# A change to a kernel

A Trainium2 kernel in raw Bass. Each change is traced through the code before it is run; then its result is given, and at the end why.

## The inputs

From the reference program:

~~~python
kernel_name = 'mk_gps_d1_gnn_r8_b7d7e5'
~~~

The reference program's inputs, by name, type and shape:

~~~text
x: float32 [6250, 512]
src: int32 [100000]
dst: int32 [100000]
L0_gnn_W: float32 [512, 512]
L0_gnn_b: float32 [512]
L0_mix_qkv_weight: float32 [1536, 512]
L0_mix_proj_weight: float32 [512, 512]
L0_mix_proj_bias: float32 [512]
L0_ffn_Wg: float32 [512, 8]
L0_ffn_W1: float32 [8, 512, 256]
L0_ffn_W2: float32 [8, 256, 512]
~~~

## The kernel

This version passes the check below. Parts that the changes do not touch are left out, as marked.

~~~python
from contextlib import ExitStack
import concourse.bass as bass
from concourse import mybir
F32 = mybir.dt.float32
F32R = mybir.dt.float32r
F16 = mybir.dt.float16
BF16 = mybir.dt.bfloat16
I32 = mybir.dt.int32
U32 = mybir.dt.uint32
ALU = mybir.AluOpType
ACT = mybir.ActivationFunctionType
AX_X = mybir.AxisListType.X
P = 128
N, D = 6250, 512
E = 100000
H, DH = 16, 32
NEXP, FF = 8, 256
C = D // P
# ... lines 19 to 25 stand in the diff
ROWT = 8
ER = ET // ROWT
EFULL = E // (ROWT * P)
EREST = E - EFULL * ROWT * P
PAD_DST = 8191
XPARTS = 7
EARLY = NT * 2 // 7
NWB = 3 * D // P
PAIRS = 2 * NT * P // (2 * P) + NEXP
CHUNK = 7
AHEAD = 4
REGION = 2 ** 13
LOWEST = -3.0e38
LN_EPS = 1e-5
# ... lines 40 to 46 stand in the diff
        body(2 * j, 0, j)
        body(2 * j + 1, 1, j)
    body(NT - 1, 0, NT // 2)
def some_node_tiles(eng, body, first, end):
    with eng.Fori(first, end) as j:
        body(2 * j, 0, j)
        body(2 * j + 1, 1, j)
def tile_pairs(eng, body):
    assert NT % 8 == 1
    with eng.Fori(0, NT // 8) as j:
        for b in range(4):
            body(4 * j + b, 2, b)
    body(NT // 2, 1, 0)
def node_tiles_ahead(eng, start, finish):
    start(0, 0)
    with eng.Fori(0, NT // 2) as j:
# ... lines 63 to 67 left out
def staggered(eng, *stages):
# ... lines 69 to 74 left out
    assert NT % 4 == 1 and most <= 4
    for t in range(-most, 0):
        run(t, t % 4)
    with eng.Fori(0, turns // 4) as j:
# ... lines 79 to 82 left out
def rows_of(t):
    return LAST if isinstance(t, int) and t == NT - 1 else P
def turn(pe, out, rows, ident, chunks=C):
# ... lines 86 to 88 left out
def product(pe, out, left, right, chunks=C, ready=None):
    for c in range(chunks):
        if ready:
            ready(c)
        for a, b in ((1, 0), (0, 1), (0, 0)):
            last = pe.matmul(out, left[a][:, c, :], right[b][:, c, :],
                             start=c == 0 and a == 1, stop=c == chunks - 1 and a + b == 0)
    return last
def mix(nc, sb_in, ps_in, sem, turns, settle, acc, stats, k_sum, kv, ident, ones, dinv_down, x, q_rows, x2_rows,
        w_gnn, b_gnn, w_proj, b_proj):
    scope = ExitStack()
    with scope:
        sb, ps = sb_in(scope), ps_in(scope)
        proj_rows = sb("proj_rows", [P, C, D], F32)
        proj_t = sb("proj_t", [P, C, D], F32)
        gnn_raw = sb("gnn_raw", [P, C, D], F32)
        gnn_w = [sb(f"gnn_w_{n}", [P, C, D], F32R) for n in ("hi", "lo")]
        mixer = [sb(f"mixer_{n}", [P, C, D], F32R) for n in ("hi", "lo")]
        kv_heads = sb("kv_heads", [P, C, P], F32)
# ... lines 108 to 113 left out
        q_t = [[sb(f"q_t{b}{n}", [P, C, P], F32R) for n in ("hi", "lo")] for b in (0, 1)]
        a_t = [[sb(f"a_t{b}{n}", [P, C, P], F32R) for n in ("hi", "lo")] for b in (0, 1)]
# ... lines 116 to 126 left out
        x_loaded = [sem(f"x_loaded_c{b}") for b in range(4)]
# ... lines 128 to 132 left out
        g_set, x2_stored, stats_set = sem("g_set"), sem("x2_stored"), sem("stats_set_c")
        with nc.Block() as block:
            @block.sync
            def _(sp):
                sp.dma_start(proj_rows[:, :, :], w_proj.rearrange("(r p) d -> p r d", p=P)).then_inc(proj_loaded, 16)
                sp.dma_start(gnn_raw[:, :, :], w_gnn.rearrange("(c p) d -> p c d", p=P)).then_inc(gnn_loaded, 16)
                for rows, bias in ((b_gnn_rows, b_gnn), (b_proj_rows, b_proj)):
                    sp.dma_start(rows[:, :], bias.rearrange("(a d) -> a d", a=1).broadcast_to([P, D])
                                 ).then_inc(biases_loaded, 16)
                sp.wait_ge(proj_turned, C)
                sp.wait_ge(mixer_summed, C)
# ... lines 144 to 146 left out
                def load_x(t, b):
                    sp.wait_ge(x2_set, t + 1)
                    r = rows_of(t)
                    sp.dma_start(x_rows[b][0:r, :], x[bass.ds(t * P, r), :]).then_inc(x_loaded[b], 16)
                def store(t, b):
                    sp.wait_ge(x2_set, t + 5)
                    sp.dma_start(x2_rows[bass.ds(t * P, P), :], acc[:, t, :]).then_inc(x2_stored, 16)
# ... lines 154 to 156 left out
            def _(pool):
# ... lines 158 to 161 left out
                def times_k(t, b):
                    pool.wait_ge(q_loaded[b], (t - b) * 4 + 16)
                    pool.wait_ge(den_step, 3 * t + 1)
                    settle(pool)
                    pool.tensor_tensor(qk[b % 2][:, :], q[b][:, :], k_all[:, :], ALU.mult).then_inc(qk_set, 1)
                def add_bias(t, b):
                    pool.wait_ge(x_loaded[b], (t - b) * 4 + 16)
                    pool.tensor_tensor(x_rows[b][:, :], x_rows[b][:, :], b_proj_rows[:, :], ALU.add
                                       ).then_inc(x_biased, 1)
                def add_up(t, b):
                    pool.wait_ge(g_set, t + 2)
                    settle(pool)
                    pool.tensor_tensor(acc[:, t, :], x_rows[b][:, :], g[b % 2][:, :], ALU.add).then_inc(x2_set, 1)
                staggered(pool, (3, times_k), (2, add_bias), (0, add_up))
            @block.tensor
            def _(pe):
                pe.matmul(ps_a[:, :], ones[:, :], k_sum[:, :], start=True, stop=True).then_inc(k_all_summed, 1)
                pe.wait_ge(proj_loaded, 16)
                for r in range(C):
# ... lines 181 to 183 left out
                pe.wait_ge(proj_copied, C)
                for c in range(C):
# ... lines 186 to 189 left out
                pe.wait_ge(mixer_lo_set, C)
# ... lines 191 to 206 left out
            def _(act):
                act.wait_ge(gnn_loaded, 16)
                act.copy(gnn_w[0][:, :, :], gnn_raw[:, :, :]).then_inc(gnn_hi_set, 1)
                for c in range(C):
# ... lines 211 to 216 left out
                def scale_sum(t, b):
                    act.activation(a_rows[:, :], acc[:, t, :], ACT.Copy, scale=dinv_down[:, bass.ds(t, 1)]
# ... lines 219 to 221 left out
            def _(dve):
# ... lines 223 to 228 left out
                for c in range(C):
# ... lines 230 to 233 left out
                for r in range(C):
                    dve.wait_ge(proj_turned, r + 1)
                    dve.tensor_copy(proj_t[:, :, r * P:(r + 1) * P], ps_q[:, :].rearrange("p (c o) -> p c o", c=C)
# ... lines 237 to 240 left out
                for c in range(C):
# ... lines 242 to 251 left out
                def divide(t, b):
# ... lines 253 to 260 left out
                    dve.tensor_tensor(q[b][:, :].rearrange("p (h d) -> p h d", h=H),
                                      q[b][:, :].rearrange("p (h d) -> p h d", h=H),
                                      den_inv[:, :].rearrange("p (h a) -> p h a", a=1).broadcast_to([P, H, DH]),
# ... lines 264 to 274 left out
                def moments(t, b):
                    dve.wait_ge(x2_set, t + 5)
                    settle(dve)
                    dve.bn_stats(stats[:, t, :], acc[:, t, :]).then_inc(stats_set, 1)
                staggered(dve, (2, low_parts), (3, divide), (0, moments), (1, add_products))
                dve.wait_ge(stats_set, NT)
def route(nc, sb_in, keep, ps_in, sem, turns, settle, acc, stats, ident, w_gate, w1, w2, sorted_rows):
    place = keep("place", [P, NT, 2], I32)
    top_w = keep("top_w", [P, 2, NT], F32)
    bounds = keep("bounds", [1, NEXP + 1], I32)
    pair_row = keep("pair_row", [1, PAIRS + 2], I32)
    rest_count = keep("rest_count", [1, 1], I32)
    zeros = keep("zero_rows", [P, D], F32)
    raw = [[keep(f"w{m}_raw{b}", [P, k, n], F32) for b in (0, 1)] for m, k, n in ((1, C, FF), (2, FF // P, D))]
    scope = ExitStack()
    with scope:
        sb, ps = sb_in(scope), ps_in(scope)
        gate = sb("gate", [P, C, NEXP], F32)
# ... lines 293 to 296 left out
        xn_t = [sb(f"xn_t_d{n}", [P, C, P], F32) for n in range(CHUNK)]
# ... lines 298 to 313 left out
        pairs_i, pairs_j = sb("pairs_i", e8, I32), sb("pairs_j", e8, I32)
# ... lines 315 to 321 left out
        zero_from = sb("zero_from", [1, NEXP], I32)
# ... lines 323 to 335 left out
        with nc.Block() as block:
            @block.sync
            def _(sp):
# ... lines 339 to 345 left out
                settle(sp)
                for e in range(NEXP):
                    row = sp.value_load(zero_from[0:1, e:e + 1], min_val=0, max_val=NEXP * REGION - 2 * P)
                    sp.dma_start(sorted_rows[bass.ds(row, 2 * P), :].rearrange("(t p) d -> p t d", p=P),
                                 zeros[:, :].rearrange("p (a d) -> p a d", a=1).broadcast_to([P, 2, D])
# ... lines 351 to 353 left out
            def _(pool):
                pool.memset(zeros[:, :], 0.0).then_inc(const_set, 1)
# ... lines 356 to 370 left out
                for t in range(NT):
# ... lines 372 to 374 left out
                    for n in (0, 1):
                        pool.indirect_dma_start(sorted_rows, bass.IndirectOffsetOnAxis(place[:, t, n:n + 1], 0),
                                                acc[:, t, :], None).then_inc(scattered, 16)
                pool.wait_ge(scattered, 16 * 2 * NT)
            @block.tensor
            def _(pe):
# ... lines 381 to 386 left out
                def finish(t, n):
                    pe.wait_ge(x_copied, t + 3)
                    for c in range(C):
                        last = pe.matmul(ps_logits[n // 4][0:NEXP, n % 4 * P:(n % 4 + 1) * P], gate[:, c, :],
                                         xn_t[n][:, c, :], start=c == 0, stop=c == C - 1)
# ... lines 392 to 401 left out
                def turn_logits(k):
                    pe.wait_ge(logits_t_set, 2 * k + 4)
                    pe.wait_ge(logits_copied, k + 1)
                    settle(pe)
# ... lines 406 to 409 left out
                def count_picks(k):
                    pe.wait_ge(picked_set, k + 1)
                    pe.wait_ge(counted, k + 1)
                    for n in range(CHUNK):
                        left = picked_before[:, :] if n == 0 else picked[:, n - 1, :]
                        pe.matmul(ps_rank[:, n * NEXP:CHUNK * NEXP], ones_b[:, :],
                                  left.rearrange("p (a e) -> p a e", a=1).broadcast_to([P, CHUNK - n, NEXP]),
# ... lines 417 to 420 left out
                with pe.Fori(1, NT // CHUNK) as k:
# ... lines 422 to 428 left out
            def _(act):
                act.sem_inc(x_copied, 2)
                act.sem_inc(acc_set, CHUNK)
                with act.Fori(0, NT // CHUNK) as k:
                    for n, b in enumerate(bank_of):
# ... lines 434 to 437 left out
                        act.copy(acc[:, t, :], xn[n][:, :]).then_inc(acc_set, 1)
                        if n in (3, CHUNK - 1):
                            act.wait_ge(gated, t + CHUNK + 1)
                            act.wait_ge(logits_turned, k + 1)
                            settle(act)
# ... lines 443 to 448 left out
            def _(dve):
# ... lines 450 to 458 left out
                even, odd = stats[:, :, 1], stats[:, :, 4]
                moment(dve.tensor_tensor(half_a[:, :], even, odd, ALU.add))
                moment(dve.tensor_tensor(half_b[:, :], even, odd, ALU.subtract))
                moment(dve.tensor_tensor(half_c[:, :], stats[:, :, 2], stats[:, :, 5], ALU.add))
# ... lines 463 to 470 left out
                def normalise(k, n):
                    t = k * CHUNK + n
                    dve.wait_ge(acc_set, t + 1)
                    dve.tensor_scalar(xn[n][:, :], acc[:, t, :], mean[:, bass.ds(t, 1)], rstd[:, bass.ds(t, 1)],
                                      ALU.subtract, ALU.mult).then_inc(xn_set, 1)
                def wide(x, n=CHUNK):
                    if x.shape[1] == n:
                        return x.rearrange("p (t a) -> p t a", a=1).broadcast_to([P, n, NEXP])
                    return x.rearrange("p (a e) -> p a e", a=1).broadcast_to([P, n, NEXP])
                def run(k, steps, before, in_chunk):
# ... lines 481 to 483 left out
                    settle(dve)
                def pick(values, top, number, one_hot):
                    return [
# ... lines 487 to 490 left out
                        lambda: dve.tensor_tensor(one_hot[:, :, :], wide(falling[:, :]), wide(number[:, :]), ALU.is_equal)]
# ... lines 492 to 502 left out
                def picks(k):
# ... lines 504 to 511 left out
                    for to, one_hot in zip(all_picks, (first, second)):
                        dve.tensor_copy(to[:, these, :], one_hot[:, :, :])
# ... lines 514 to 528 left out
                with dve.Fori(1, NT // CHUNK - 1) as k:
# ... lines 530 to 569 left out
                step(dve.tensor_tensor(reached[:, :, :], real_pair[:, :].rearrange("p (g a) -> p g a", a=1).broadcast_to(wide_pairs),
                                       ends[0:1, 0:NEXP - 1].rearrange("p (a e) -> p a e", a=1).broadcast_to(wide_pairs),
                                       ALU.is_ge))
                step(dve.tensor_tensor(reached_steps[:, :, :], reached[:, :, :], shift_steps[:, :].rearrange(
                    "p (a e) -> p a e", a=1).broadcast_to(wide_pairs), ALU.mult))
# ... lines 575 to 578 left out
                for n, one_hot in enumerate(all_picks):
                    step(dve.tensor_tensor(all_mark[:, :, :], one_hot[:, :, :], wide(shift[:, :], NT), ALU.mult))
# ... lines 581 to 588 left out
    return place, top_w, bounds, pair_row, rest_count, zeros, raw
def experts(nc, sb_in, ps_in, sem, turns, settle, ident, x2_rows, sorted_rows, expert_rows, place, top_w,
            bounds, pair_row, rest_count, zeros, raw, w1, w2, out):
    scope = ExitStack()
    with scope:
        sb, ps = sb_in(scope), ps_in(scope)
        FC = FF // P
        w1_t, w2_t = ([[sb(f"w{m}_{b}{part}", [P, k, n], F32R) for part in ("hi", "lo")] for b in (0, 1)]
                      for m, k, n in ((1, C, FF), (2, FC, D)))
        rows = sb("rows", [P, 2, D], F32)
        x_t = [sb(f"x_t{m}", [P, C, 2 * P], F32R) for m in ("hi", "lo")]
# ... lines 600 to 602 left out
        place_now = [sb(f"place_now{b}", [P, 4, 2], I32) for b in (0, 1)]
# ... lines 604 to 621 left out
        with nc.Block() as block:
            @block.sync
            def _(sp):
# ... lines 625 to 630 left out
                with sp.Fori(count, PAIRS + 1) as pair:
                    sp.dma_start(expert_rows[bass.ds(pair * 2 * P, 2 * P), :].rearrange("(t p) d -> p t d", p=P),
                                 zeros[:, :].rearrange("p (a d) -> p a d", a=1).broadcast_to([P, 2, D])
# ... lines 634 to 636 left out
                def load_and_store(g):
                    sp.wait_ge(x_turned, 2 * g + 4)
                    settle(sp)
# ... lines 640 to 644 left out
                with sp.Fori(0, NT) as g:
                    load_and_store(g)
                    sp.dma_start(x2[:, g, :], x2_rows[bass.ds(g * P, P), :]).then_inc(x2_loaded, 16)
                with sp.Fori(NT, count) as g:
                    load_and_store(g)
                sp.wait_ge(rows_loaded, pairs_of(sp) * 16 + 32)
                settle(sp)
            @block.gpsimd
            def _(pool):
# ... lines 654 to 658 left out
                def split(e, b):
# ... lines 660 to 662 left out
                    settle(pool)
# ... lines 664 to 666 left out
                    settle(pool)
# ... lines 668 to 671 left out
                    settle(pool)
# ... lines 673 to 676 left out
                with pool.Fori(1, NEXP // 2 - 1) as j:
# ... lines 678 to 683 left out
                settle(pool)
                pool.wait_ge(rest_zeroed, pool.value_load(rest_count[0:1, 0:1], min_val=16, max_val=16 * PAIRS))
                settle(pool)
                def copy_places(t, b, tiles=4):
                    pool.wait_ge(combined, t + 1)
                    settle(pool)
                    pool.tensor_copy(place_now[b][:, 0:tiles, :], place[:, bass.ds(t, tiles), :]).then_inc(place_copied, 1)
                def choose(t, n):
                    pool.wait_ge(combined, t + 1)
                    settle(pool)
# ... lines 694 to 696 left out
                with pool.Fori(0, NT // 8) as j:
# ... lines 698 to 706 left out
            def _(pe):
# ... lines 708 to 722 left out
                with pe.Fori(0, NEXP // 2) as j:
                    for b in (0, 1):
                        e = 2 * j + b
                        pe.wait_ge(weights_split, 4 * e + 4)
                        settle(pe)
                        first = pe.value_load(bounds[0:1, bass.ds(e, 1)], min_val=0, max_val=PAIRS - 1)
                        end = pe.value_load(bounds[0:1, bass.ds(e + 1, 1)], min_val=1, max_val=PAIRS)
                        with pe.Fori(first, end) as g:
# ... lines 731 to 734 left out
            def _(act):
# ... lines 736 to 738 left out
                def high_x(g, n):
                    act.wait_ge(x_turned, 2 * g + n + 1)
                    act.copy(x_t[0][:, :, n * P:(n + 1) * P], ps_x[n][:, :].rearrange("p (c r) -> p c r", c=C)
# ... lines 742 to 744 left out
                with act.Fori(0, pairs_of(act)) as g:
# ... lines 746 to 762 left out
            def _(dve):
# ... lines 764 to 766 left out
                def low_x(g, n):
                    dve.wait_ge(x_hi_set, 2 * g + n + 1)
                    these = slice(n * P, (n + 1) * P)
                    dve.tensor_tensor(x_t[1][:, :, these], ps_x[n][:, :].rearrange("p (c r) -> p c r", c=C),
# ... lines 771 to 777 left out
                with dve.Fori(0, pairs_of(dve)) as g:
# ... lines 779 to 795 left out
                with dve.Fori(0, NT // 4) as j:
# ... lines 797 to 799 left out
def build(nc, x, src, dst, w_gnn, b_gnn, w_qkv, w_proj, b_proj, w_gate, w1, w2, out, stop=4):
# ... lines 801 to 805 left out
    window_rows = nc.dram_tensor("window_rows", [2 * NG], I32, kind="Internal").ap()
    everything = ExitStack()
    with everything:
        def sem(name):
            return everything.enter_context(nc.semaphore(name))
        def sb_in(scope):
            return lambda name, shape, dt: scope.enter_context(nc.sbuf_tensor(name, shape, dt))
        def ps_in(scope):
            return lambda name, shape: scope.enter_context(nc.psum_tensor(name, shape, F32))
        keep = sb_in(everything)
        ident = keep("ident", [P, P], F32)
        ones = keep("ones", [P, P], F32)
        mean = keep("mean", [P, NT], F32)
        rstd = keep("rstd", [P, NT], F32)
        dinv_down = keep("dinv_down", [P, NT], F32)
# ... lines 821 to 827 stand in the diff
        edge_scope = ExitStack()
        sb = sb_in(edge_scope)
        src_col = sb("src_col", [P, ET], I32)
        dst_col = sb("dst_col", [P, ET], F32)
        windows = sb("windows", [1, 2, NG], I32)
        tile_start = sb("tile_start", [P, NT], F32)
        iota = sb("iota", [P, P], BF16)
        w_t = [sb(f"w_qkv_t{n}", [P, C, 3 * D], F32R) for n in ("hi", "lo")]
        scope = ExitStack()
        with scope:
# ... lines 838 to 847 stand in the diff
            dst_in_tile = sb("dst_in_tile", [P, ET], BF16)
            number = sb("number", [P, P, BATCH], BF16)
            one_hot_lo = [r[:, :].bitcast(BF16).rearrange("p (n e) -> p n e", e=BATCH) for r in edge_rows]
            one_hot_hi = [sb(f"one_hot_hi{b}", [P, NT, BATCH], BF16) for b in (0, 1)]
            zeros = sb("zeros_b", [P, P], BF16)
            degree = sb("degree", [P, NT], F32)
            dinv_up = sb("dinv_up", [P, NT], F32)
            w_plain = [sb(f"w_plain{b}", [P, C, P], F32) for b in (0, 1)]
            stats = sb("stats", [P, NT, 6], F32)
            dinv, row_scale, var_eps, mean_sum, mean_gap, square_sum, gap_square, square_mean, minus_half = (
                sb(n, [P, NT], F32) for n in ("dinv", "row_scale", "var_eps", "mean_sum", "mean_gap",
                                              "square_sum", "gap_square", "square_mean", "minus_half"))
            parts = [r[:, :].bitcast(F16).rearrange("p (t a d) -> p t a d", t=2, a=2)
                     for r in edge_rows_f + edge_rows]
            w_rows = [sb(f"w_rows{b}", [P, D], F32) for b in (0, 1)]
            turned = [ps(f"turned{b}", [P, 512]) for b in (0, 1)]
            ps_deg = ps("ps_deg", [P, 512])
            per = NT // XPARTS
# ... lines 866 to 872 stand in the diff
            edges_turned = sem("edges_turned")
            edges_copied = sem("edges_copied")
            w_turned, w_copied, w_hi_set, w_lo_set = (sem(n) for n in ("w_turned", "w_copied", "w_hi_set", "w_lo_set"))
            one_hots_built = [sem(f"one_hots_built{b}") for b in (0, 1)]
            one_hots_used = sem("one_hots_used")
            degrees_summed, degree_set, roots_set = sem("degrees_summed"), sem("degree_set"), sem("roots_set")
            stats_set, moment_step, var_set = sem("stats_set"), sem("moment_step"), sem("var_set")
            acc_set, hi_part_set, lo_part_set = sem("acc_set"), sem("hi_part_set"), sem("lo_part_set")
            parts_stored = [sem(f"parts_stored{b}") for b in range(4)]
            turns = sem("turns")
            def settle(eng):
                eng.sem_inc(turns, 1)
            with nc.Block() as block:
                @block.sync
                def _(sp):
                    sp.wait_ge(edges_padded, 2)
                    for rows, col, loaded in zip(edge_rows, (src, dst), edges_loaded):
                        full = EFULL * ROWT * P
                        sp.dma_start(rows[0:EFULL, :], col[0:full].rearrange("(r e) -> r e", e=ROWT * P)
                                     ).then_inc(loaded, 16)
                        sp.dma_start(rows[EFULL:EFULL + 1, 0:EREST],
                                     col[full:E].rearrange("(r e) -> r e", r=1)).then_inc(loaded, 16)
                    sp.wait_ge(tail_zeroed, 1)
                    for n in range(XPARTS):
# ... lines 897 to 904 stand in the diff
                            sp.dma_start(w_rows[b][:, :], w_qkv[bass.ds((2 * j + b) * P, P), :]
# ... lines 906 to 912 stand in the diff
                                 ).then_inc(windows_loaded, 16)
                    def store_parts(u, tiles, b):
                        sp.wait_ge(lo_part_set, u + 1)
                        sp.dma_start(table[bass.ds(2 * u * P, tiles * P), :].rearrange("(t p) d -> p t d", p=P),
                                     parts[b][:, 0:tiles, :, :].rearrange("p t a d -> p t (a d)")
                                     ).then_inc(parts_stored[b], 16)
                    tile_pairs(sp, store_parts)
                    sp.wait_ge(windows_loaded, 16)
                    for b in range(4):
                        sp.wait_ge(parts_stored[b], 16 * (NT // 8 + 1 + (b == 0)))
                @block.gpsimd
                def _(pool):
# ... lines 925 to 928 left out
                    pool.memset(zeros[:, :], 0.0).then_inc(consts_set, 1)
# ... lines 930 to 938 left out
                    pool.affine_select(out=real_row[:, :], in_=ones[:, 0:1], compare_op=ALU.is_gt, fill=0.0,
                                       base=LAST, pattern=[[0, 1]], channel_multiplier=-1).then_inc(consts_set, 1)
                    pool.memset(minus_half[:, :], -0.5).then_inc(consts_set, 1)
                    pool.wait_ge(consts_set, 7)
                    with pool.Fori(0, NWB // 2) as j:
                        for b in (0, 1):
                            cols = bass.ds((2 * j + b) * P, P)
                            pool.wait_ge(w_hi_set, 2 * j + b + 1)
                            settle(pool)
# ... lines 948 to 954 left out
                def _(pe):
# ... lines 956 to 959 left out
                    for k in (0, 1):
                        pe.wait_ge(edge_step, k + 1)
                        for b in range(ROWT):
                            pe.wait_ge(edges_copied, n + 1)
                            pe.transpose(turned[n % 2][:, 0:ER], edge_rows_f[k][0:ER, b * P:(b + 1) * P],
                                         ident[0:ER, 0:ER]).then_inc(edges_turned, 1)
                            n += 1
                    pe.wait_ge(edges_copied, n + 2)
                    pe.matmul(ps_deg[:, 0:NT], zeros[:, :], zeros[:, 0:NT], start=True, stop=False,
# ... lines 969 to 976 left out
                    with pe.Fori(0, NWB // 2) as j:
# ... lines 978 to 983 left out
                    pe.matmul(ps_deg[:, 0:NT], zeros[:, :], zeros[:, 0:NT], start=False, stop=True,
                              skip_group_check=True).then_inc(degrees_summed, 1)
                @block.scalar
                def _(act):
# ... lines 988 to 990 left out
                    with act.Fori(0, NWB // 2) as j:
                        for b in (0, 1):
# ... lines 993 to 997 left out
                            settle(act)
                            act.copy(w_t[0][:, :, bass.ds((2 * j + b) * P, P)], w_plain[b][:, :, :]).then_inc(w_hi_set, 1)
                    def high_part(u, tiles, b):
                        act.wait_ge(acc_set, 2 * u + tiles)
                        act.wait_ge(parts_stored[b], (u - b) * 4 + 16)
                        settle(act)
                        act.copy(parts[b][:, 0:tiles, 0, :], acc[:, bass.ds(2 * u, tiles), :]).then_inc(hi_part_set, 1)
                    tile_pairs(act, high_part)
                @block.vector
                def _(dve):
                    dve.memset(acc[P - DH:P, NT - 1, :], 0.0).then_inc(tail_zeroed, 1)
                    dve.sem_inc(edges_copied, 2)
                    steps = 0
                    def step(ins):
                        nonlocal steps
                        ins.then_inc(edge_step, 1)
                        steps += 1
                    def after_steps():
                        dve.wait_ge(edge_step, steps)
                    for k in (0, 1):
# ... lines 1018 to 1024 stand in the diff
                    step(dve.tensor_copy(w_ends_i[0:ER], w_ends[0:ER]))
                    after_steps()
                    step(dve.tensor_single_scalar(w_tile_i[0:ER], w_ends_i[0:ER], 7, ALU.arith_shift_right))
                    after_steps()
                    step(dve.tensor_scalar(w_clamped[0:ER, 0, :], w_tile_i[0:ER, 0, :], NT - 1, None, ALU.min))
                    step(dve.tensor_scalar(w_clamped[0:ER, 1, :], w_tile_i[0:ER, 1, :], NT - 1, 1,
                                           ALU.min, ALU.add))
                    assert steps == 8
                    n = 0
                    for k in (0, 1):
                        col = (src_col, dst_col)[k]
                        for b in range(ROWT):
                            dve.wait_ge(edges_turned, n + 1)
                            dve.tensor_copy(col[:, b:ET:ROWT], turned[n % 2][:, 0:ER]).then_inc(edges_copied, 1)
# ... lines 1039 to 1043 left out
                    after_steps()
                    step(dve.tensor_copy(dst_tile[:, :], hi_i[:, :]))
                    after_steps()
                    step(dve.scalar_tensor_tensor(dst_in_tile[:, :], dst_tile[:, :], -float(P), dst_col[:, :],
                                                  ALU.mult, ALU.add))
                    after_steps()
                    dve.wait_ge(number_set, 1)
                    def one_hots(t, b, j):
                        dve.wait_ge(one_hots_used, t + 1)
                        for to, table_, n in ((one_hot_lo[b], dst_in_tile, P), (one_hot_hi[b][:, :, :], dst_tile, NT)):
                            these = table_[:, bass.ds(t * BATCH, BATCH)].rearrange("p (a e) -> p a e", a=1)
                            last = dve.tensor_tensor(to, number[:, 0:n, :], these.broadcast_to([P, n, BATCH]),
# ... lines 1056 to 1066 stand in the diff
                        nonlocal moments
                        ins.then_inc(moment_step, 1)
                        moments += 1
                    def after():
                        dve.wait_ge(moment_step, moments)
                    even, odd = stats[:, :, 1], stats[:, :, 4]
                    moment(dve.tensor_tensor(mean_sum[:, :], even, odd, ALU.add))
                    moment(dve.tensor_tensor(mean_gap[:, :], even, odd, ALU.subtract))
                    moment(dve.tensor_tensor(square_sum[:, :], stats[:, :, 2], stats[:, :, 5], ALU.add))
                    after()
                    moment(dve.tensor_scalar(mean[:, :], mean_sum[:, :], 0.5, None, ALU.mult))
                    moment(dve.scalar_tensor_tensor(gap_square[:, :], mean_gap[:, :], 0.25, mean_gap[:, :],
# ... lines 1079 to 1093 left out
                    def scaled_rows(u, tiles, b):
                        for n in range(tiles):
                            t = 2 * u + n
                            dve.tensor_scalar(acc[:, t, :], acc[:, t, :], mean[:, bass.ds(t, 1)],
                                              row_scale[:, bass.ds(t, 1)], ALU.subtract, ALU.mult).then_inc(acc_set, 1)
                    def low_part(u, tiles, b):
                        dve.wait_ge(hi_part_set, u + 1)
                        dve.tensor_tensor(parts[b][:, 0:tiles, 1, :], acc[:, bass.ds(2 * u, tiles), :],
# ... lines 1102 to 1104 left out
                    with dve.Fori(0, ahead) as j:
# ... lines 1106 to 1115 left out
        with scope:
            sb, ps = sb_in(scope), ps_in(scope)
            ring = sb("gathered", [P, GPT, GE, 2, D], F16)
            src_now = [sb(f"src_now{b}", [P, GPT * GE], I32) for b in (0, 1)]
            one_hot = sb("one_hot", [P, 2, GE, P], F16)
            x_rows = [sb(f"x_rows_b{b}", [P, D], F32) for b in (0, 1)]
            xn_t = [sb(f"xn_t{n}", [P, C, P], F32R) for n in ("hi", "lo")]
            q = sb("q", [P, D], F32)
            k = sb("k", [P, D], F32)
            zeros = sb("zeros_b2", [P, P], BF16)
            ps_turn = ps("ps_turn", [P, 512])
            ps_qv, ps_k, ps_kv = ps("ps_qv", [P, 512]), ps("ps_k", [P, 512]), ps("ps_kv", [P, 512])
            ps_sum = ps("ps_sum", [P, 2, 512])
            ps_mark = ps("ps_mark", [P, 512])
            landed = [sem(f"group_landed{g}") for g in range(GPT)]
            src_copied, group_summed = sem("src_copied"), sem("group_summed")
            one_hot_built, pair_summed, pair_added = sem("one_hot_built"), sem("pair_summed"), sem("pair_added")
            x_loaded = [sem(f"x_loaded_b{b}") for b in (0, 1)]
# ... lines 1134 to 1136 left out
            k_added, kv_summed, zeros_set = sem("k_added"), sem("kv_summed"), sem("zeros_set")
            with nc.Block() as block:
                @block.sync
                def _(sp):
                    def load_x(t, b, j):
                        sp.wait_ge(xn_turned, t + 1)
                        r = rows_of(t)
                        sp.dma_start(x_rows[b][0:r, :], x[bass.ds(t * P, r), :]).then_inc(x_loaded[b], 16)
                    node_tiles(sp, load_x)
                @block.gpsimd
                def _(pool):
                    def gather(t, b, j):
                        pool.wait_ge(group_summed, GPT * t + 1)
                        settle(pool)
                        pool.tensor_copy(src_now[b][:, :], src_col[:, bass.ds(GPT * GE * t, GPT * GE)]
                                         ).then_inc(src_copied, 1)
                        pool.wait_ge(src_copied, t + 1)
                        for g in range(GPT):
                            pool.wait_ge(group_summed, GPT * t + g + 1)
                            settle(pool)
                            for e in range(GE):
                                pool.indirect_dma_start(
                                    ring[:, g, e, :, :].rearrange("p a d -> p (a d)"), None, table,
                                    bass.IndirectOffsetOnAxis(src_now[b][:, g * GE + e:g * GE + e + 1], 0)
                                ).then_inc(landed[g], 16)
                    node_tiles(pool, gather)
                @block.tensor
# ... lines 1164 to 1173 stand in the diff
                    def sum_group(t, g):
                        at = GPT * t + g
                        first = pe.value_load(windows[0:1, 0, bass.ds(at, 1)], min_val=0, max_val=NT - 1)
                        end = pe.value_load(windows[0:1, 1, bass.ds(at, 1)], min_val=1, max_val=NT)
                        pe.wait_ge(landed[g], 16 * GE * t + 16 * GE)
                        settle(pe)
                        with pe.Fori(first, end):
                            now = pe.snap(pair, min_val=1, max_val=NG * NT)
                            half = pe.snap(now % 2)
                            pe.wait_ge(one_hot_built, now)
                            settle(pe)
                            for e in range(GE):
                                for part in (0, 1):
                                    last = pe.matmul(ps_sum[:, half, :], one_hot[:, half, e, :], ring[:, g, e, part, :],
                                                     start=e == 0 and part == 0, stop=e == GE - 1 and part == 1)
                            last.then_inc(pair_summed, 1)
# ... lines 1190 to 1207 stand in the diff
                            cols = slice(c * P, (c + 1) * P)
                            last = pe.matmul(ps_kv[:, cols], v[:, cols], k[:, cols], start=False, stop=False,
# ... lines 1210 to 1216 stand in the diff
                    act.sem_inc(q_stored, 16)
                    def tile(t, b, j):
                        act.wait_ge(xn_turned, t + 3)
                        act.copy(xn_t[0][:, :, :].rearrange("p c n -> p (c n)"), ps_turn[:, :]).then_inc(xn_hi_set, 1)
                        act.wait_ge(q_ready, t + 1)
                        act.wait_ge(q_stored, 16 * t + 16)
                        act.activation(q[:, :], ps_qv[:, :], ACT.Relu).then_inc(q_set, 1)
                        act.wait_ge(q_set, t + 1)
                        act.dma_start(q_rows[bass.ds(t * P, P), :], q[:, :]).then_inc(q_stored, 16)
                        act.wait_ge(k_ready, t + 1)
                        act.wait_ge(k_added, t + 1)
                        act.activation(k[:, :], ps_k[:, :], ACT.Relu).then_inc(k_set, 1)
                        act.wait_ge(v_ready, t + 1)
                        act.copy(v[:, :], ps_qv[:, :]).then_inc(v_set, 1)
                    node_tiles(act, tile)
                    act.wait_ge(q_stored, 16 * NT + 16)
# ... lines 1233 to 1239 stand in the diff
                    dve.reg_mov(pair, 1)
                    dve.reg_mov(window_before, 0)
                    def add_pair(before, window):
                        dve.wait_ge(pair_summed, before + 1)
                        dve.wait_ge(pair_added, before + 1)
                        dve.tensor_tensor(acc[:, window, :], acc[:, window, :], ps_sum[:, before % 2, :], ALU.add
                                          ).then_inc(pair_added, 1)
                    def sum_group(t, g):
                        at = GPT * t + g
                        first = dve.value_load(windows[0:1, 0, bass.ds(at, 1)], min_val=0, max_val=NT - 1)
                        end = dve.value_load(windows[0:1, 1, bass.ds(at, 1)], min_val=1, max_val=NT)
                        with dve.Fori(first, end) as window:
                            now = dve.snap(pair, min_val=1, max_val=NG * NT)
                            half = dve.snap(now % 2)
                            start = tile_start[:, bass.ds(window, 1)]
                            for e in range(GE):
                                last = dve.tensor_scalar(one_hot[:, half, e, :], iota[:, :], start,
                                                         dst_col[:, bass.ds(at * GE + e, 1)], ALU.add, ALU.is_equal)
                            last.then_inc(one_hot_built, 1)
                            add_pair(now - 1, dve.snap(window_before, min_val=0, max_val=NT - 1))
                            dve.reg_add(pair, now, 1)
                            dve.reg_mov(window_before, window)
                    def normalise(t, b):
                        dve.wait_ge(x_loaded[b], (t - b) * 8 + 16)
                        dve.tensor_scalar(x_rows[b][:, :], x_rows[b][:, :], mean[:, bass.ds(t, 1)],
                                          rstd[:, bass.ds(t, 1)], ALU.subtract, ALU.mult).then_inc(xn_set, 1)
                    def tile(t, b, j):
                        sum_group(t, 0)
                        dve.wait_ge(xn_hi_set, t + 1)
                        dve.tensor_tensor(xn_t[1][:, :, :], ps_turn[:, :].rearrange("p (c n) -> p c n", c=C),
                                          xn_t[0][:, :, :].bitcast(F32), ALU.subtract).then_inc(xn_lo_set, 1)
                        for g in range(1, GPT):
                            sum_group(t, g)
                        dve.wait_ge(k_set, t + 1)
                        dve.wait_ge(k_added, t + 1)
                        dve.tensor_tensor(k_sum[:, :], k_sum[:, :], k[:, :], ALU.add).then_inc(k_added, 1)
                        if rows_of(t) == P:
                            normalise(t + 1, 1 - b)
                    normalise(0, 0)
                    node_tiles(dve, tile)
                    dve.drain()
                    now = dve.snap(pair, min_val=1, max_val=NG * NT + 1)
                    add_pair(now - 1, dve.snap(window_before, min_val=0, max_val=NT - 1))
                    dve.wait_ge(kv_summed, NT + 1)
                    dve.tensor_copy(v[:, :], ps_kv[:, :])
# ... lines 1285 to 1297 stand in the diff
        experts(nc, sb_in, ps_in, sem, turns, settle, ident, x2_rows, sorted_rows, expert_rows, *routing, w1, w2, out)
_INS = ['x', 'src', 'dst', 'L0_gnn_W', 'L0_gnn_b', 'L0_mix_qkv_weight', 'L0_mix_proj_weight',
        'L0_mix_proj_bias', 'L0_ffn_Wg', 'L0_ffn_W1', 'L0_ffn_W2']
def kernel(**inputs):
    import numpy as _np
    import concourse.bacc as _bacc
    from concourse import mybir as _mybir
    from concourse.bass_utils import run_bass_kernel_spmd as _run
    nc = _bacc.Bacc("TRN2", target_bir_lowering=False, num_devices=1)
    arrays, args = {}, []
    for name in _INS:
        a = _np.ascontiguousarray(inputs[name])
        arrays[f"in_{name}"] = a
        args.append(nc.dram_tensor(f"in_{name}", a.shape, _mybir.dt.from_np(a.dtype), kind="ExternalInput").ap())
    args.append(nc.dram_tensor("out_0", (N, D), _mybir.dt.float32, kind="ExternalOutput").ap())
# ... lines 1313 to 1315 left out
~~~

## The check

Each version is built for the chip and then run in the instruction-level simulator with its race detector on. The run must end, and the outputs must be finite and agree with the reference within bounds. A version can fail by a data race, a semaphore race, a deadlock, NaN or inf, wrong values, a read of memory that it has not written, or a refusal by the build. The simulator fills memory that was never written with NaN and refuses most reads of bytes that still belong to an earlier tile. The race detector takes semaphore waits and drains, with what follows from them, as order. Queue order serves between TensorE's matmuls and transposes, except in the row-tile case below; on another engine it does not order a compute instruction's write after an earlier compute instruction's read, whatever the distance. It also counts as data races, when nothing orders them, two engines on one PSUM bank and 32-partition quadrant, reads included; two matmuls from different row tiles of one tiling mode into one bank and quadrant; and two Pool instructions in which different Q7 cores both read or both write the same 16 partitions, the cores being counted from each operand's start partition. A wait on an engine's compute instruction covers its earlier compute instructions. Most reads of SBUF or PSUM bytes last written under another tensor's name are refused, padding included.

## Change 1, to the kernel above

~~~diff
--- before.py
+++ after.py
@@ -19,7 +19,7 @@
 NT = -(-N // P)
 LAST = N - (NT - 1) * P
 ET = 16 * NT
-GE = 4
+GE = 2
 NG = ET // GE
 GPT = NG // NT
 BATCH = ET // NT
@@ -40,7 +40,7 @@
 DIV_EPS = 1e-15
 SLOPE = 0.01
 TABLE_SCALE = 1024.0
-assert ET * P >= E and ER <= P and NT % 2 == 1 and GPT == 4 and EREST > 0 and NT % XPARTS == 0
+assert ET * P >= E and ER <= P and NT % 2 == 1 and GPT % 4 == 0 and EREST > 0 and NT % XPARTS == 0
 assert NT % CHUNK == 0 and CHUNK % 2 == 1 and REGION >= NT * P + 2 * P
 def node_tiles(eng, body):
     with eng.Fori(0, NT // 2) as j:
@@ -821,7 +821,6 @@
         real_row = keep("real_row", [P, 1], F32)
         acc_scope = everything.enter_context(ExitStack())
         acc = sb_in(acc_scope)("acc", [P, NT, D], F32)
-        x2_stats = sb_in(acc_scope)("x2_stats", [P, NT, 6], F32)
         kv_scope = ExitStack()
         k_sum = sb_in(kv_scope)("k_sum", [P, D], F32)
         v = sb_in(kv_scope)("v", [P, D], F32)
@@ -838,10 +837,10 @@
             sb, ps = sb_in(scope), ps_in(scope)
             edge_rows = [sb(f"{n}_rows", [P, ROWT * P], I32) for n in ("src", "dst")]
             edge_rows_f = [sb(f"{n}_rows_f", [P, ROWT * P], F32) for n in ("src", "dst")]
-            w_ends = sb("window_ends", [P, 2, 2], F32)
-            w_ends_i = sb("window_ends_i", [P, 2, 2], I32)
-            w_tile_i = sb("window_tiles_i", [P, 2, 2], I32)
-            w_clamped = sb("window_tiles", [P, 2, 2], I32)
+            w_ends = sb("window_ends", [P, 2, ROWT // GE], F32)
+            w_ends_i = sb("window_ends_i", [P, 2, ROWT // GE], I32)
+            w_tile_i = sb("window_tiles_i", [P, 2, ROWT // GE], I32)
+            w_clamped = sb("window_tiles", [P, 2, ROWT // GE], I32)
             dst_i = sb("dst_i", [P, ET], I32)
             hi_i = sb("dst_tile_i", [P, ET], I32)
             dst_tile = sb("dst_tile", [P, ET], BF16)
@@ -866,7 +865,7 @@
             edges_loaded = [sem("src_loaded"), sem("dst_loaded")]
             windows_stored, windows_loaded = sem("windows_stored"), sem("windows_loaded")
             w_loaded = [sem(f"w_loaded{b}") for b in (0, 1)]
-            x_loaded = [sem(f"x_loaded{n}") for n in range(XPARTS)]
+            x_loaded = sem("x_loaded")
             tail_zeroed, number_set = sem("tail_zeroed"), sem("number_set")
             edges_padded, consts_set = sem("edges_padded"), sem("consts_set")
             edge_step = sem("edge_step")
@@ -897,8 +896,8 @@
                         full = per - (n == XPARTS - 1)
                         sp.dma_start(acc[:, n * per:n * per + full, :],
                                      x[n * per * P:(n * per + full) * P, :].rearrange("(t p) d -> p t d", p=P)
-                                     ).then_inc(x_loaded[n], 16)
-                    sp.dma_start(acc[0:LAST, NT - 1, :], x[(NT - 1) * P:N, :]).then_inc(x_loaded[XPARTS - 1], 16)
+                                     ).then_inc(x_loaded, 16)
+                    sp.dma_start(acc[0:LAST, NT - 1, :], x[(NT - 1) * P:N, :]).then_inc(x_loaded, 16)
                     with sp.Fori(0, NWB // 2) as j:
                         for b in (0, 1):
                             sp.wait_ge(w_turned, 2 * j + b + 1)
@@ -906,7 +905,7 @@
                                          ).then_inc(w_loaded[b], 16)
                     sp.wait_ge(edge_step, 8)
                     for side in (0, 1):
-                        sp.dma_start(window_rows[side * NG:(side + 1) * NG].rearrange("(r g) -> r g", g=2),
+                        sp.dma_start(window_rows[side * NG:(side + 1) * NG].rearrange("(r g) -> r g", g=ROWT // GE),
                                      w_clamped[0:ER, side, :]).then_inc(windows_stored, 16)
                     sp.wait_ge(windows_stored, 32)
                     sp.dma_start(windows[:, :, :], window_rows.rearrange("(a s g) -> a s g", a=1, s=2)
@@ -1018,7 +1017,7 @@
                         dve.wait_ge(edges_loaded[k], 32)
                         step(dve.tensor_copy(edge_rows_f[k][0:ER, :], edge_rows[k][0:ER, :]))
                     after_steps()
-                    dst_groups = edge_rows_f[1][0:ER, :].rearrange("r (g e) -> r g e", g=2)
+                    dst_groups = edge_rows_f[1][0:ER, :].rearrange("r (g e) -> r g e", g=ROWT // GE)
                     step(dve.tensor_reduce(w_ends[0:ER, 0, :], dst_groups, AX_X, ALU.min))
                     step(dve.tensor_reduce(w_ends[0:ER, 1, :], dst_groups, AX_X, ALU.max))
                     after_steps()
@@ -1056,11 +1055,10 @@
                                                      ALU.is_equal)
                         last.then_inc(one_hots_built[b], 1)
                     some_node_tiles(dve, one_hots, 0, EARLY)
-                    for n in range(XPARTS):
-                        dve.wait_ge(x_loaded[n], 16 + 16 * (n == XPARTS - 1))
-                        settle(dve)
-                        with dve.Fori(n * per, (n + 1) * per) as t:
-                            dve.bn_stats(stats[:, t, :], acc[:, t, :]).then_inc(stats_set, 1)
+                    dve.wait_ge(x_loaded, 16 * (XPARTS + 1))
+                    settle(dve)
+                    with dve.Fori(0, NT) as t:
+                        dve.bn_stats(stats[:, t, :], acc[:, t, :]).then_inc(stats_set, 1)
                     dve.wait_ge(stats_set, NT)
                     moments = 0
                     def moment(ins):
@@ -1164,10 +1162,11 @@
                 def _(pe):
                     pe.sem_inc(group_summed, GPT)
                     pe.sem_inc(xn_turned, 2)
-                    pe.wait_ge(zeros_set, 2)
-                    pe.matmul(ps_kv[:, :], zeros[:, :], one_hot[:, 0, :, :].bitcast(BF16).rearrange("p e n -> p (e n)"),
+                    pe.wait_ge(zeros_set, 1)
+                    nothing = zeros[:, :].rearrange("p (a n) -> p a n", a=1).broadcast_to([P, C, P])
+                    pe.matmul(ps_kv[:, :], zeros[:, :], nothing,
                               start=True, stop=False, skip_group_check=True)
-                    pe.matmul(ps_sum[:, 0, :], zeros[:, :], one_hot[:, 0, :, :].bitcast(BF16).rearrange("p e n -> p (e n)"),
+                    pe.matmul(ps_sum[:, 0, :], zeros[:, :], nothing,
                               start=True, stop=True).then_inc(pair_summed, 1)
                     pair = pe.alloc_register("pair")
                     pe.reg_mov(pair, 1)
@@ -1190,18 +1189,21 @@
                             pe.reg_add(pair, now, 1)
                         pe.matmul(ps_mark[0:2, 0:2], zeros[:, 0:2], zeros[:, 0:2], start=True, stop=True
                                   ).then_inc(group_summed, 1)
+                    def sum_quarter(t, quarter):
+                        for g in range(quarter * GPT // 4, (quarter + 1) * GPT // 4):
+                            sum_group(t, g)
                     def tile(t, b, j):
                         pe.wait_ge(xn_set, t + 1)
                         turn(pe, ps_turn, x_rows[b], ident[:, :]).then_inc(xn_turned, 1)
-                        sum_group(t, 0)
+                        sum_quarter(t, 0)
                         pe.wait_ge(xn_lo_set, t + 1)
                         product(pe, ps_qv[:, :], xn_t, [w[:, :, 0:D] for w in w_t]).then_inc(q_ready, 1)
-                        sum_group(t, 1)
+                        sum_quarter(t, 1)
                         product(pe, ps_k[:, :], xn_t, [w[:, :, D:2 * D] for w in w_t]).then_inc(k_ready, 1)
-                        sum_group(t, 2)
+                        sum_quarter(t, 2)
                         pe.wait_ge(q_set, t + 1)
                         product(pe, ps_qv[:, :], xn_t, [w[:, :, 2 * D:3 * D] for w in w_t]).then_inc(v_ready, 1)
-                        sum_group(t, 3)
+                        sum_quarter(t, 3)
                         pe.wait_ge(k_set, t + 1)
                         pe.wait_ge(v_set, t + 1)
                         for c in range(C):
@@ -1210,7 +1212,7 @@
                                              skip_group_check=True)
                         last.then_inc(kv_summed, 1)
                     node_tiles(pe, tile)
-                    pe.matmul(ps_kv[:, :], zeros[:, :], one_hot[:, 0, :, :].bitcast(BF16).rearrange("p e n -> p (e n)"),
+                    pe.matmul(ps_kv[:, :], zeros[:, :], nothing,
                               start=False, stop=True, skip_group_check=True).then_inc(kv_summed, 1)
                 @block.scalar
                 def _(act):
@@ -1233,7 +1235,6 @@
                 @block.vector
                 def _(dve):
                     dve.memset(zeros[:, :], 0.0).then_inc(zeros_set, 1)
-                    dve.memset(one_hot[:, 0, :, :], 0.0).then_inc(zeros_set, 1)
                     dve.memset(k_sum[:, :], 0.0).then_inc(k_added, 1)
                     dve.sem_inc(pair_added, 1)
                     pair, window_before = dve.alloc_register("pair"), dve.alloc_register("window_before")
@@ -1285,13 +1286,14 @@
         edge_scope.close()
         if stop < 3:
             return
+        def right(name, shape, dt):
+            return everything.enter_context(nc.sbuf_tensor(name, shape, dt, side="right"))
+        x2_stats = right("x2_stats", [P, NT, 6], F32)
         mix(nc, sb_in, ps_in, sem, turns, settle, acc, x2_stats, k_sum, v, ident, ones, dinv_down, x, q_rows, x2_rows,
             w_gnn, b_gnn, w_proj, b_proj)
         kv_scope.close()
         if stop < 4:
             return
-        def right(name, shape, dt):
-            return everything.enter_context(nc.sbuf_tensor(name, shape, dt, side="right"))
         routing = route(nc, sb_in, right, ps_in, sem, turns, settle, acc, x2_stats, ident, w_gate, w1, w2,
                         sorted_rows)
         acc_scope.close()
~~~

### Trace

1. Hunks in order.
- `GE` 4 → 2: `ET` = 784 stays, `NG` 196 → 392, `GPT` 4 → 8; touches `ring`, `src_now`, `one_hot`, `windows`, `window_rows`, `landed`, `group_summed`.
- Assert relaxed to `GPT % 4 == 0`.
- `x2_stats` leaves `acc_scope`.
- `w_ends`, `w_ends_i`, `w_tile_i`, `w_clamped` become [P, 2, 4].
- `x_loaded` becomes one semaphore.
- Eight loads of `acc` increment it.
- `window_rows` store uses g = 4.
- `dst_groups` uses g = 4.
- One wait `x_loaded >= 128`, one `Fori(0, NT)` of `bn_stats`.
- PE waits `zeros_set >= 1`; openers of `ps_kv` and `ps_sum[:, 0]` read `nothing`, a broadcast of `zeros`.
- `sum_quarter` runs two groups per quarter.
- Closer of `ps_kv` reads `nothing`.
- Memset of `one_hot[:, 0]` removed.
- `x2_stats` allocated on the right side before `mix`; `right` defined earlier.

2. Shapes of the windows. `ER` = 784 / 8 = 98 rows of 1024 edges. With g = 4 each group is 256 edges = `GE * P`. Row r, group g gives index 4r + g, last 391 = `NG` − 1; `window_rows[side*392:(side+1)*392]` as (r g) is [98, 4], equal to `w_clamped[0:98, side, :]`. The copy `col[:, b:ET:ROWT]` puts block b of row r in column 8r + b. Group `at` uses columns `at*2 + e` = 8r + 2g + e, blocks 2g and 2g+1 of row r, which are edges g·256 to g·256 + 255. The reduce and the one-hot columns cover the same edges. `steps == 8` is unchanged.

3. `x_loaded`. Seven part loads and the tail load give 8 × 16 = 128 = `16 * (XPARTS + 1)`. Can the wait pass early? The Trainium skill, DMA: Bandwidth & Descriptors, warns that with several DMAs in flight on one semaphore a partial count can be filled by a later DMA. The only printed wait is the full total, which needs every increment. `bn_stats` for t = 0..48 then reads landed data; tile 48's tail partitions 96–127 were zeroed before `sp.wait_ge(tail_zeroed, 1)`. `stats_set` still reaches 49. The later blocks declare their own semaphores, `x_loaded_b*` and `x_loaded_c*`. Pool and ACT lines of this block are partly left out.

4. Gather ring. PE seeds `group_summed` with 8. Pool, t = 0: waits 1, copies `src_col[:, 0:16]`, then waits g + 1 ≤ 8, all met by the seed. t = 1, g = 0: waits 9, the marker matmul after group (0,0) has been summed; g = 7 waits 16, group (0,7). t = 48, g = 7 waits 392 = 8 + 384, the marker of group (47,7). Rewrite of `src_now[b]` at t = 2 waits 17; the markers of all tile 0 groups precede it, each behind its `landed[g]` wait. `landed[g]` gets 2 × 16 per tile; PE waits `32t + 32`: 32, 800 at t = 24, 1568 at t = 48. The next tile's gathers into slot g are issued only after that group's marker, so each wait equals the total outstanding. `ring` stays 8 × 2 × 2 × 512 × 2 = 32768 bytes, `src_now` 16 columns. Four more semaphores come, six go.

5. Deadlock between PE and DVE? PE order for tile t: turn, groups 0 and 1, wait `xn_lo_set`. DVE order: group 0, wait `xn_hi_set`, write `xn_t[1]`, groups 1–7. So PE waits `one_hot_built` for group 1 before it waits `xn_lo_set`. DVE reaches group 1 after `xn_hi_set >= t+1`; ACT gives that after `xn_turned >= t + 3`, the turn of tile t, issued before group 0. ACT's earlier waits of tile t−1 (`v_ready`, `k_added >= t`) come from PE's tile t−1 products and DVE's add of tile t−2. DVE in group 0 waits `pair_summed` of the previous pair only, which PE sums without waiting for DVE's later work. DVE's `k_set` wait after group 7 needs `k_ready`, given after group 3. PE's turn of t+1 needs `normalise(t + 1)`, which follows DVE's building of group 7 and the add of the pair before its last. No cycle forms.

6. Order of `xn_t` and PSUM under the new interleave. ACT rewrites `xn_t[0]` after turn t+1, which follows all products of tile t on PE. DVE rewrites `xn_t[1]` after `xn_hi_set`, the same chain. PE's turn into `ps_turn` waits `xn_set`, incremented after DVE's read of `ps_turn`, and that read waited on ACT's copy. `ps_sum` halves: pair n's matmuls wait `one_hot_built >= n`; those one-hots follow on DVE the add of pair n−2, and the check lets a wait on a compute instruction cover earlier compute instructions of that engine. `one_hot[:, half]` is rewritten for pair n after the wait `pair_summed >= n − 1` inside `add_pair(n − 2)`, which counts the opener plus pairs up to n−2, its last readers.

7. Removed memset. It gave the second `zeros_set` increment; the wait drops to 1, met by `dve.memset(zeros...)`, so PE reads `zeros` after its write. Who writes `one_hot` before PE reads it? Pair 1 writes half 1, e = 0, 1; pair 2 writes half 0, e = 0, 1; the matmuls read only `one_hot[:, half, e, :]` for e < 2 after `one_hot_built`. No other printed reader remains. `add_pair(0, 0)` reads `ps_sum[:, 0]` after `pair_summed >= 1`, the opener, which writes zeros. `memset(k_sum)` now follows `memset(zeros)` on other bytes.

8. The operand `nothing`. It is [128, 4, 128] BF16 in SBUF with step 0 in the middle dimension, 512 moving columns into a [128, 512] bank, same dtype as the stationary `zeros[:, :]`. The Trainium skill, SBUF — State Buffer, says partitions come from dim 0 alone and later dims are element steps along the partition; step 0 rereads the 128 written elements, inside the tensor. The Trainium skill, PSUM — Partial Sum Buffer, allows 512 fp32 columns per matmul. A 3-D moving operand against a 2-D output: `count_picks` builds the same form, `broadcast_to([P, CHUNK - n, NEXP])` into `ps_rank[:, n * NEXP:CHUNK * NEXP]`, with step 0 on a middle dimension of up to 7. The element count 4 × 128 = 512 matches. `start=True` still writes all 512 columns of `ps_kv`, so later `start=False` matmuls add onto zero. `nothing` is in scope for the closer.

9. `x2_stats` on the right. It is 49 × 6 × 4 = 1176 bytes, allocated after `edge_scope.close()`. `moments` writes `stats[:, t, :]` for all 49 tiles under that name, behind `x2_set >= t + 5`; `route` reads after `dve.wait_ge(stats_set, NT)` and the block end. Earlier users of those bytes belong to finished blocks. Release order: `acc_scope` now holds `acc` alone; right-side tensors close in reverse with `everything`. In the edge phases it frees 1176 bytes against growth of 1568 (`windows` to 3136) + 64 in phase one; in phase two `one_hot` shrinks by 1024. In `experts` it now stays, 1176 bytes more; lines 600–602 and 604–621 are left out, so no total can be formed.

10. Loop counts. `max_val=NG * NT` scales. Eight groups per tile double the `value_load` and `Fori` sites on PE and DVE; each has the same form as before, and the Trainium skill does not say how many registers an engine has. The declaration of `window_rows` uses `2 * NG`.

11. Weighing. No printed line shows a fault: semaphore counts agree, no cycle forms, every read has a writer. The remaining risks are refusals by the build for registers or space, which cannot be totalled. The riskiest new access is PE's read of `nothing`, closed by `pe.wait_ge(zeros_set, 1)`; next is `bn_stats` on `acc`, closed by `dve.wait_ge(x_loaded, 16 * (XPARTS + 1))`. The version is expected to pass.

Verdict before the run: it passes the check (chance of passing: 72 in 100).

### Result

The version passed the check.

## Why change 1 passed

A near version was refused by the build:

~~~text
AssertionError: ran out of SBUF while allocating tensor zeros_b2 (dt.bfloat16[128, 128]); need 256B, have 224B (base=229120, top=229344)
  line 1317, in kernel: build(nc, *args, stop=4)
  line 1125, in build: zeros = sb("zeros_b2", [P, P], BF16)
  line 812, in <lambda>: return lambda name, shape, dt: scope.enter_context(nc.sbuf_tensor(name, shape, dt))
~~~

From that version to this one (the hunks that bear on the fault; 6 others are left out):

~~~diff
--- before.py
+++ after.py
@@ -822,5 +822,4 @@
         acc_scope = everything.enter_context(ExitStack())
         acc = sb_in(acc_scope)("acc", [P, NT, D], F32)
-        x2_stats = sb_in(acc_scope)("x2_stats", [P, NT, 6], F32)
         kv_scope = ExitStack()
         k_sum = sb_in(kv_scope)("k_sum", [P, D], F32)
@@ -1290,4 +1287,7 @@
         if stop < 3:
             return
+        def right(name, shape, dt):
+            return everything.enter_context(nc.sbuf_tensor(name, shape, dt, side="right"))
+        x2_stats = right("x2_stats", [P, NT, 6], F32)
         mix(nc, sb_in, ps_in, sem, turns, settle, acc, x2_stats, k_sum, v, ident, ones, dinv_down, x, q_rows, x2_rows,
             w_gnn, b_gnn, w_proj, b_proj)
~~~

The tightest place is SBUF space in the gather phase. The rule comes from the message: the build refuses a tensor that does not fit below `top=229344`.

`GE = 2` grows `windows` from 1568 to 3136 bytes. It belongs to `edge_scope`, so it is still live in the gather phase, where `one_hot` shrinks only from 2048 to 1024. The net growth is 544 bytes.

The near version kept `x2_stats = sb_in(acc_scope)(...)` live through that phase. It failed at the phase's last SBUF tensor, `zeros_b2`: "need 256B, have 224B", 32 bytes short. The earlier passing kernel had the same line and was protected by the 544 bytes it did not use, which left about 512 spare (computed, not run).

This version removes that line and allocates `x2_stats = right("x2_stats", [P, NT, 6], F32)` after `edge_scope.close()`. That takes 49 × 6 × 4 = 1176 bytes out of the gather phase and leaves about 1144 spare (computed, not run). The move is safe because the first printed use is the `bn_stats` write in `moments` inside `mix`, and `route` reads the tensor afterwards. The pass is a build and simulator result; the chip was not run.

The trace in hindsight. Step 9 held the deciding place but did not close it. It listed 1176, 1568, 64 and 1024 correctly, yet counted the growth of `windows` under phase one only and never netted the gather phase, where it also stays live.

Step 11's "space, which cannot be totalled" holds for `experts`, where lines are left out, but is false for the gather phase. The printed tensors of the gather phase add to 211,540 bytes before padding, about 1,300 bytes below about 212,800. It named `nothing` as the riskiest place and missed this margin.

Steps 3, 9 and 10 rested on left-out lines or unknown limits, and step 8 on the form in `count_picks`. The result settles registers, space in `experts` and the broadcast operand for the build and the simulator.

To carry over. When a constant resizes tensors of a long-lived scope, add up the bytes of every phase in which they stay live. An allocation moved to a later point in the same change may be what makes the fullest phase fit.
